# A change to a kernel

A Trainium2 kernel in raw Bass for eight cores. Each change is traced through the code before it is run; then its result is given, and at the end why.

## The inputs

The reference program's inputs, by name, type and shape, before any split over the cores:

~~~text
x: float32 [16, 512, 384]
adj: float32 [16, 512, 512]
L0_gnn_Wq: float32 [384, 384]
L0_gnn_Wk: float32 [384, 384]
L0_gnn_Wv: float32 [384, 384]
L0_gnn_bv: float32 [384]
L0_gnn_Wo: float32 [384, 384]
L0_gnn_bo: float32 [384]
L1_gnn_Wq: float32 [384, 384]
L1_gnn_bq: float32 [384]
L1_gnn_Wk: float32 [384, 384]
L1_gnn_bk: float32 [384]
L1_gnn_Wv: float32 [384, 384]
L1_gnn_bv: float32 [384]
L1_gnn_beta: float32 []
~~~

## The kernel

This version passes the check below. Parts that the changes do not touch are left out, as marked.

~~~python
from contextlib import ExitStack
from concourse import mybir
F32 = mybir.dt.float32
F32R = mybir.dt.float32r
ALU = mybir.AluOpType
ACT = mybir.ActivationFunctionType
P = 128
CORES = 8
ALL_GRAPHS = 16
B = ALL_GRAPHS // CORES
N, D, H = 512, 384, 12
HD = D // H
GH = P // HD
G = H // GH
C = N // P
HALF = N // 2
BLOCKS = 2 * G
WAVES = G * C
SLOTS_OF_UNIT = GH * WAVES
HELD = 2
RING = 3
WORK = 4
MASKED = -9000000000000000.0
LN_EPS = 1e-5
BIG = 3.0e38
DMA = 16
PIECES = 9
FIRST_PIECES, SECOND_PIECES = 3, 6
ONE = 2
PARTS = {"x": 1, "q": 1, "k": 2, "v": 2, "n": 1, "w": 1, "r": 1}
FREED_AFTER = {"t": 1, "x": 2, "q": 2, "k": 3, "v": 3, "n": 2, "r": 2, "w": 2}
FIRST_STEPS = [("q", 0), ("k", 0), 0, 1, 2, 3]
SCHEDULES = {
# ... lines 34 to 48 left out
        ("k", "next", 0, 32), ("v", "next", 0, 35), ("v", "next", 1, 36), ("v", "next", 2, 39),
        ("q", "next", 1, 39), ("v", "next", 3, 42), ("k", "next", 1, 45)],
    (1, 1): [
        ("n", "post", 0, 7), ("n", "post", 1, 8), ("n", "post", 2, 9), ("n", "post", 3, 11),
        ("q", "own", 2, 14), ("k", "own", 2, 16), ("n", "own", 0, 46), ("n", "own", 1, 46)],
}
ON_DVE = {
    (0, 0): (2, 5, 7, 14, 20, 23, 27, 29, 35, 36, 42, 43),
    (0, 1): (2, 3, 13, 16, 21, 25, 28, 31, 32, 39, 46),
    (1, 0): (1, 3, 6, 7, 10, 12, 17, 22, 27, 28, 31, 32, 38, 39, 44, 45),
    (1, 1): (4, 7, 14, 17, 22, 26, 30, 31, 33, 35, 36, 39, 40, 43, 44, 45),
}
SPLIT_ATTENDED = (12, 13, 14)
BIAS_SLOTS = (36, 40, 44, 47)
NORM_SLOT = (21, 14)
NORMED_SLOT = (23, 24)
WEIGH_AT = (4, 4, 4, 4)
O_COPY_AT = 6
UNITS = tuple(ON_DVE)
class Unit:
    def __init__(self, layer, graph):
        self.layer, self.graph = layer, graph
    def before(self):
        return Unit(self.layer, self.graph - 1) if self.graph or not self.layer else Unit(0, B - 1)
LAST = Unit(1, B - 1)
class Signal:
    def __init__(self, sem, layer0=1, layer1=None):
        self.sem = sem
        self.per = (layer0, layer0 if layer1 is None else layer1)
    def at(self, unit, count):
        return unit.graph * self.per[unit.layer] + unit.layer * B * self.per[0] + count
    def begun(self, unit, count):
        return self.at(unit, count) > 0
def is_last(unit):
    return unit.layer == LAST.layer and unit.graph == LAST.graph
def place(t):
    wave, h = t // GH, t % GH
    block = wave // 2
    return block, block // 2, block % 2, wave % 2, h
def two_layer_graph_attention(nc, x, x_turned, adj, wq0, wk0, wv0, bv0, wo0, bo0,
                              wq1, bq1, wk1, bk1, wv1, bv1, beta, out):
    with ExitStack() as ctx:
        def sb(name, shape, dt=F32):
            return ctx.enter_context(nc.sbuf_tensor(name, [P] + shape, dt))
        def signal(name, layer0=1, layer1=None):
            return Signal(ctx.enter_context(nc.semaphore(name)), layer0, layer1)
# ... lines 95 to 115 left out
        xT_lo = sb("xT_lo", [G, N], F32R)
        attT_hi, attT_lo = xT_hi, xT_lo
        qk = sb("qk", [2, 4, N], F32R)
        v_sb = sb("v_sb", [G, C, P])
        minus_s = sb("minus_s", [HELD, GH, N])
        probs = minus_s
        probsT = sb("probsT", [2, GH, C, HALF])
        minus_max = sb("minus_max", [RING, 2, GH])
        sums = sb("sums", [RING, 2, GH])
        live_row = sb("live_row", [C, H])
        rinv = sb("rinv", [C, H])
        oT = sb("oT", [G, N])
        stats = sb("stats", [C, 6])
# ... lines 129 to 131 left out
        ps_s = ctx.enter_context(nc.psum_tensor("ps_s", [P, GH, N], F32))
        ps_work = ctx.enter_context(nc.psum_tensor("ps_work", [P, WORK, N], F32))
# ... lines 134 to 139 left out
        w_pool_hi, w_pool_out = signal("w_pool_hi"), signal("w_pool_out")
# ... lines 141 to 143 left out
        xT_next_hi = signal("xT_next_hi")
        xin_loaded = [signal(f"xin_loaded{i}") for i in range(B)]
        raw_loaded = signal("raw_loaded", 2 * DMA)
        scored = signal("scored", SLOTS_OF_UNIT)
        maxed = signal("maxed", SLOTS_OF_UNIT)
        expd = signal("expd", SLOTS_OF_UNIT)
        turned = signal("turned", SLOTS_OF_UNIT)
        turned_out_act, turned_out_dve = signal("turned_out_act"), signal("turned_out_dve")
        o_ready, o_out = signal("o_ready", BLOCKS), signal("o_out", BLOCKS)
        inverting = signal("inverting", 3 * BLOCKS, 0)
        inverted = signal("inverted", BLOCKS)
        spread_out = signal("spread_out", G, 0)
        bias_masked = signal("bias_masked", 0, C)
        bias_out = signal("bias_out", C)
# ... lines 158 to 173 left out
        def nodes(t, unit):
            return t[unit.graph].rearrange("(c p) d -> p c d", p=P)
        def features(t):
            return t.rearrange("(t p) n -> p t n", p=P)
        def wide(tile):
            return tile.rearrange("p (t n) -> p t n", t=G)
        first_raw = probsT[:].rearrange("p b h c q -> p (b h c q)")
        xT_raw = wide(first_raw[:, 0:G * N])
        v_raw = wide(first_raw[:, G * N:G * N + G * D])
        xT_next_raw = wide(scratch[:].rearrange("p c d -> p (c d)"))
        q_raw = wide(x_rows[:, 1].rearrange("p c d -> p (c d)")[:, 0:G * D])
        k_raw = wide(oT[:].rearrange("p g n -> p (g n)")[:, 0:G * D])
        one, rest, every = slice(0, P), slice(P, D), slice(0, D)
# ... lines 187 to 191 left out
        def parts_of(i):
            _, m, columns, landed, factor = pieces[i]
            hi, lo = (wo_hi[:], wo_lo[:]) if m is None else (w_hi[:, m], w_lo[:, m])
            return hi[:, :, columns], lo[:, :, columns], landed[:, :, columns], factor
# ... lines 196 to 200 left out
        def jobs_in(slot, own, post, nxt):
            whose_unit = {"own": own, "post": post, "next": nxt}
            return [(kind, whose_unit[whose], i, slot - start)
                    for kind, whose, i, start in SCHEDULES[own.layer, own.graph] if start <= slot < start + PARTS[kind]]
        def jobs_done(slot, own, post, nxt):
            return [(kind, unit, i) for kind, unit, i, part in jobs_in(slot, own, post, nxt)
                    if part == PARTS[kind] - 1]
        def first_steps():
            return [step if step in range(GH) else (step[0], Unit(0, 0), step[1]) for step in FIRST_STEPS]
        def last_jobs():
            return [("n", LAST, i) for i in range(C // 2, C)]
        def qk_parts(unit, g):
            halves = qk[:, (G * (B * unit.layer + unit.graph) + g) % 2]
            return {"q": (halves[:, 0], halves[:, 1]), "k": (halves[:, 2], halves[:, 3])}
        def two_groups_before(unit, g):
            return (unit, g - 2) if g >= 2 else (unit.before(), G + g - 2)
        def weighed_at(slot, own, post):
            if slot > 2 * GH:
                return own, slot // (2 * GH) - 1
            return None if post is None else (post, BLOCKS - 1)
        def key(kind, unit, i):
            return kind, unit.layer, unit.graph, i
        def seats():
            taken, until, holder = {}, [0] * WORK, [None] * WORK
            def take(kind, unit, i, freed):
                seat = min(range(WORK), key=lambda n: until[n])
                taken[key(kind, unit, i)] = seat, holder[seat]
                until[seat], holder[seat] = freed, (kind, unit, i)
            for n, step in enumerate(first_steps()):
                if not isinstance(step, int):
                    take(*step, n - 100)
            slots_before = [0]
            def unit(own, post, nxt):
                for slot in range(SLOTS_OF_UNIT):
                    now = slots_before[0] + slot
                    take("t", own, slot, now + FREED_AFTER["t"])
                    weighed = weighed_at(slot, own, post)
                    if slot % (2 * GH) == WEIGH_AT[0] and weighed is not None:
                        take("o", *weighed, now - WEIGH_AT[0] + O_COPY_AT + 0.9)
                    for kind, its_unit, i, part in jobs_in(slot, own, post, nxt):
                        if part == 0:
                            take(kind, its_unit, i, now + FREED_AFTER[kind])
                slots_before[0] += SLOTS_OF_UNIT
            units(unit)
            take("o", LAST, BLOCKS - 1, slots_before[0] + 1)
            for n, (kind, its_unit, i) in enumerate(last_jobs()):
                take(kind, its_unit, i, slots_before[0] + 2 + n)
            return taken
        def coming(slot, own, nxt):
            unit, t = (own, slot + GH) if slot + GH < SLOTS_OF_UNIT else (nxt, slot + GH - SLOTS_OF_UNIT)
            return None if unit is None else (unit, t)
        def copied_by_dve(unit, slot):
            return slot in ON_DVE[unit.layer, unit.graph]
        def turned_out(unit, t):
            place_in_order = UNITS.index((unit.layer, unit.graph))
            if t < 0:
                place_in_order, t = place_in_order - 1, t + SLOTS_OF_UNIT
            if place_in_order < 0:
                return None
            on_dve = [slot in ON_DVE[u] for u in UNITS[:place_in_order + 1] for slot in range(SLOTS_OF_UNIT)]
            on_dve = on_dve[:place_in_order * SLOTS_OF_UNIT + t + 1]
            return (turned_out_dve.sem, sum(on_dve)) if on_dve[-1] else (turned_out_act.sem, on_dve.count(False))
        seat_of = seats()
        def seat(kind, unit, i):
            return ps_work[:, seat_of[key(kind, unit, i)][0]]
        def seat_left(kind, unit, i):
            before = seat_of[key(kind, unit, i)][1]
            if before is None:
                return None
            kind, unit, i = before
            if kind == "t":
                return turned_out(unit, i)
            done = o_out if kind == "o" else job_out[kind]
            return done.sem, done.at(unit, i + 1)
        block = ctx.enter_context(nc.Block())
        @block.sync
        def _(sp):
            def load_weight(i):
                source, _, columns, landed, _ = pieces[i]
                sp.dma_start(landed[:, :, columns], features(source)[:, :, columns]).then_inc(w_loaded[i].sem, DMA)
            def load_raw_weight(i):
                if i > SECOND_PIECES:
                    sp.wait_ge(w_pool_out.sem, i - FIRST_PIECES)
                load_weight(i)
            def load_adj(unit, half):
                if bias_out.begun(unit, 2 * half):
                    sp.wait_ge(bias_out.sem, bias_out.at(unit, 2 * half))
                sp.dma_start(adj_raw, nodes(adj, unit)[:, 2 * half:2 * half + 2, :]).then_inc(raw_loaded.sem, DMA)
            def load_xin(graph):
                sp.dma_start(x_rows[:, graph], nodes(x, Unit(0, graph))).then_inc(xin_loaded[graph].sem, DMA)
            def store(unit):
                for c in range(C):
                    sp.wait_ge(normed.sem, normed.at(unit, c + 1))
                    sp.dma_start(out[unit.graph, P * c:P * c + P], x_rows[:, unit.graph, c]).then_inc(stored.sem, DMA)
            def unit(own, post, nxt):
                starting = post is None
                switching = nxt is not None and nxt.layer != own.layer
                if switching:
                    sp.wait_ge(bias_out.sem, bias_out.at(own, C))
                    load_raw_weight(6)
                if starting:
                    sp.wait_ge(w_pool_out.sem, 1)
                    sp.wait_ge(first_lo_out.sem, 1)
                    load_weight(5)
                    sp.wait_ge(v_placed.sem, v_placed.at(own, G))
                    sp.dma_start(xT_next_raw, features(x_turned[1])).then_inc(xT_next_loaded.sem, DMA)
                if switching:
                    load_raw_weight(7)
                elif nxt is not None:
                    load_adj(nxt, 0)
                if starting:
                    sp.wait_ge(w_pool_out.sem, 3)
                    load_xin(1)
                if switching:
                    load_raw_weight(8)
                if post is not None and post.layer:
                    store(post)
                if nxt is not None:
                    if switching:
                        sp.wait_ge(w_pool_out.sem, 6)
                        load_adj(nxt, 0)
                    load_adj(nxt, 1)
            first = Unit(0, 0)
            load_weight(0)
            load_weight(1)
            for t in range(G):
                sp.dma_start(xT_raw[:, t], x_turned[0, P * t:P * t + P]).then_inc(xT_loaded[t].sem, DMA)
            load_adj(first, 0)
            for i in (2, 3, 4):
                load_weight(i)
            sp.dma_start(bv_row[:, 0, :], bv0.partition_broadcast(P)).then_inc(setup_loaded.sem, DMA)
            sp.dma_start(bv_row[:, 1, :], bv1.partition_broadcast(P)).then_inc(setup_loaded.sem, DMA)
            sp.dma_start(bo_row[:], bo0.partition_broadcast(P)).then_inc(setup_loaded.sem, DMA)
            sp.dma_start(beta_col[:], beta.partition_broadcast(P)).then_inc(setup_loaded.sem, DMA)
            sp.dma_start(bq_col[:], bq1.rearrange("(g p) -> p g", p=P),
                         allow_slow_non_contiguous=True).then_inc(setup_loaded.sem, DMA)
            sp.dma_start(bk_col[:], bk1.rearrange("(g p) -> p g", p=P),
                         allow_slow_non_contiguous=True).then_inc(setup_loaded.sem, DMA)
            load_adj(first, 1)
            load_xin(0)
            units(unit)
            store(LAST)
            sp.wait_ge(stored.sem, B * C * DMA)
        @block.gpsimd
        def _(pool):
            def factors(which, columns):
                return factor_col[:, which, None, None].to_broadcast([P, G, columns])
            def split_weight(i):
                hi, lo, landed, factor = parts_of(i)
                n = i - FIRST_PIECES
                pool.wait_ge(w_loaded[i].sem, DMA)
                if i >= SECOND_PIECES:
                    read_by = job_ready["vqk"[i - SECOND_PIECES]]
# ... lines 354 to 383 left out
            def att_lo_part(unit, g):
                pool.wait_ge(att_hi_out.sem, att_hi_out.at(unit, g + 1))
                pool.tensor_tensor(attT_lo[:, g, :], oT[:, g, :], attT_hi[:, g, :].bitcast(F32),
                                   ALU.subtract).then_inc(att_lo_out.sem, 1)
# ... lines 388 to 417 left out
            def unit(own, post, nxt):
                switching = nxt is not None and nxt.layer != own.layer
                if post is None:
                    for c in range(2, C):
                        make_bias(own, c)
                    for g in range(2):
                        place_values(own, g)
                place_values(own, 2)
                if post is None:
                    split_weight(5)
                    add_output_bias(own)
                    split_next_x(own)
                elif post.layer == 0:
                    pool.wait_ge(v_placed.sem, v_placed.at(own, G))
                    for g in range(G):
                        spread_inverse(post, g)
                    if switching:
                        split_weight(6)
                    for g in range(G):
                        att_lo_part(post, g)
                    if switching:
                        split_weight(7)
                else:
                    add_residual(post, range(C))
                if post is not None:
                    invert_deviation(post, 1, slice(0, C))
                if switching:
                    pool.wait_ge(normed.sem, normed.at(post, C))
                    split_weight(8)
                    add_output_bias(own)
                if nxt is not None:
                    for c in range(C):
                        make_bias(nxt, c)
                    place_values(nxt, 0)
                    place_values(nxt, 1)
# ... lines 453 to 470 left out
        def _(pe):
# ... lines 472 to 478 left out
            def cols(tile, *at):
                lead, (a, b) = at[:-1], at[-1]
                return lambda t: tile[(slice(None), *lead, t, slice(a, b))]
# ... lines 482 to 493 left out
            def job(kind, unit, i, part, ps_job):
                of = PARTS[kind]
                w, xT = (w_hi, w_lo), (xT_hi, xT_lo)
                if kind == "x":
                    if i == 0:
                        pe.wait_ge(normed.sem, normed.at(Unit(0, unit.graph), C))
                    for c in range(C):
                        mm = pe.transpose(ps_job[:, P * c:P * c + P], x_rows[:, unit.graph, c, P * i:P * i + P],
                                          ident[:])
                elif kind in "qk":
                    m = "qk".index(kind)
                    if kind == "q" and i == unit.layer == unit.graph == 0:
                        mm = first_query_product(ps_job)
                    else:
                        pe.wait_ge(job_out["x"].sem, job_out["x"].at(unit, G))
                        if unit.layer or i:
                            pe.wait_ge(w_pool_out.sem, 5 + m if unit.layer else 1 + m)
                        else:
                            pe.wait_ge(first_lo_out.sem, 1 + m)
                        mm = products(ps_job, [cols(t, m, (P * i, P * i + P)) for t in w],
                                      [cols(t, (0, N)) for t in xT], part, of)
                elif kind == "v":
                    if i == 0 and part == 0:
                        pe.wait_ge(job_out["x"].sem, job_out["x"].at(unit, G))
                        weights_split, count = (w_pool_out, 4) if unit.layer else (first_lo_out, 3)
                        pe.wait_ge(weights_split.sem, count)
                    mm = products(ps_job[:, 0:D], [cols(t, (P * i, P * i + P)) for t in xT],
                                  [cols(t, 2, (0, D)) for t in w], part, of)
                elif kind == "n":
                    if i % 2 == 0:
                        pe.wait_ge(o_out.sem, o_out.at(unit, BLOCKS - 1 + i // 2))
                    for g in range(G):
                        mm = pe.transpose(ps_job[:, P * g:P * g + P], oT[:, g, P * i:P * i + P], ident[:])
                elif kind == "r":
                    pe.wait_ge(spread_out.sem, spread_out.at(unit, i + 1))
                    for c in range(C):
                        mm = pe.transpose(ps_job[:, P * c:P * c + P], spread[:, i, P * c:P * c + P], ident[:])
                elif kind == "w":
                    if i == 0:
                        pe.wait_ge(w_pool_out.sem, 3)
                        pe.wait_ge(att_lo_out.sem, att_lo_out.at(unit, G))
                    mm = products(ps_job[:, 0:D], [cols(t, (P * i, P * i + P)) for t in (attT_hi, attT_lo)],
                                  [cols(t, (0, D)) for t in (wo_hi, wo_lo)], part, of)
                if part == of - 1:
                    mm.then_inc(job_ready[kind].sem, 1)
            def wait_for_seat(kind, unit, i):
                left = seat_left(kind, unit, i)
                if left is not None:
                    pe.wait_ge(*left)
# ... lines 543 to 546 left out
            def score(unit, wave):
                g, c = wave // C, wave % C
                if c == 0:
                    pe.wait_ge(job_out["q"].sem, job_out["q"].at(unit, g + 1))
                    pe.wait_ge(job_out["k"].sem, job_out["k"].at(unit, g + 1))
                parts = qk_parts(unit, g)
                for term, (i, j) in enumerate(((0, 0), (1, 0), (0, 1))):
                    for h in range(GH):
                        t, rows = GH * wave + h, slice(HD * h, HD * h + HD)
                        if term == 0 and maxed.begun(unit, t - GH + 1):
                            pe.wait_ge(maxed.sem, maxed.at(unit, t - GH + 1))
                        mm = pe.matmul(ps_s[:, h, :], parts["q"][i][rows, P * c:P * c + P], parts["k"][j][rows],
                                       start=(term == 0), stop=(term == 2), tile_position=(HD * h, 0))
                        if term == 2:
                            mm.then_inc(scored.sem, 1)
            def turn(unit, t):
                wait_for_seat("t", unit, t)
                pe.wait_ge(expd.sem, expd.at(unit, t + 1))
                to = seat("t", unit, t)
                for kc in range(C):
                    mm = pe.transpose(to[:, P * kc:P * kc + P], probs[:, t // GH % HELD, t % GH, P * kc:P * kc + P],
                                      ident[:])
                mm.then_inc(turned.sem, 1)
            def weigh_values(unit, b, kc):
                g, half = b // 2, b % 2
                if half == 0 and kc == 0:
                    pe.wait_ge(v_placed.sem, v_placed.at(unit, g + 1))
                if kc == 0:
                    end = 2 * GH * (b + 1)
                    for t in {copied_by_dve(unit, t): t for t in range(end - 2 * GH, end)}.values():
                        pe.wait_ge(*turned_out(unit, t))
                    wait_for_seat("o", unit, b)
                to = seat("o", unit, b)
                for h in range(GH):
                    mm = pe.matmul(to[HD * h:HD * h + HD, HALF * half:HALF * half + HALF],
                                   v_sb[:, g, kc, HD * h:HD * h + HD], probsT[:, b % 2, h, kc, :],
                                   start=(kc == 0), stop=(kc == C - 1))
                if kc == C - 1:
                    mm.then_inc(o_ready.sem, 1)
            def unit(own, post, nxt):
                for slot in range(SLOTS_OF_UNIT):
                    scoring = coming(slot, own, nxt)
                    if scoring is not None and slot % GH == 0:
                        score(scoring[0], scoring[1] // GH)
                    turn(own, slot)
                    weighed = weighed_at(slot, own, post)
                    if weighed is not None:
                        for kc in [kc for kc, at in enumerate(WEIGH_AT) if at == slot % (2 * GH)]:
                            weigh_values(*weighed, kc)
                    for todo in jobs_in(slot, own, post, nxt):
                        side_job(*todo)
# ... lines 598 to 610 left out
        def _(act):
            def split_weight(i):
                hi, _, landed, factor = parts_of(i)
                act.wait_ge(w_loaded[i].sem, DMA)
                act.activation(hi, landed, ACT.Copy, scale=factor).then_inc(first_hi_out.sem, 1)
            def job(kind, unit, i):
                if kind not in "xqkv":
                    return
                ps_job = seat(kind, unit, i)
                act.wait_ge(job_ready[kind].sem, job_ready[kind].at(unit, i + 1))
                if kind == "v":
                    if i == 0 and v_placed.begun(unit, 0):
                        act.wait_ge(v_placed.sem, v_placed.at(unit, 0))
                        post = unit.before().before()
                        if post.layer:
                            act.wait_ge(summed.sem, summed.at(post, C))
                        elif post.graph >= 0:
                            act.wait_ge(job_ready["r"].sem, job_ready["r"].at(post, G))
                    act.activation(v_new[:, i, :], ps_job[:, 0:D], ACT.Copy).then_inc(job_out["v"].sem, 1)
                    return
                if kind == "x":
                    act.activation(xT_hi[:, i, :], ps_job, ACT.Copy).then_inc(job_hi[kind].sem, 1)
                    return
                covered_unit, covered = two_groups_before(unit, i)
                if scored.begun(covered_unit, GH * C * (covered + 1)):
                    act.wait_ge(scored.sem, scored.at(covered_unit, GH * C * (covered + 1)))
                hi = qk_parts(unit, i)[kind][0]
                if unit.layer:
                    col = (bq_col if kind == "q" else bk_col)[:, i:i + 1]
                    done = act.activation(hi, ps_job, ACT.Identity, bias=col)
                else:
                    done = act.activation(hi, ps_job, ACT.Copy)
                done.then_inc(job_hi[kind].sem, 1)
            def att_hi_part(unit, own, g):
                act.wait_ge(job_ready["k"].sem, job_ready["k"].at(own, G))
                act.wait_ge(job_out["r"].sem, job_out["r"].at(unit, g + 1))
                act.activation(attT_hi[:, g, :], oT[:, g, :], ACT.Copy).then_inc(att_hi_out.sem, 1)
            def exponentials(unit, t):
                b, _, _, c, h = place(t)
                if t % (2 * GH) == 0:
                    if inverted.begun(unit, b - RING + 1):
                        act.wait_ge(inverted.sem, inverted.at(unit, b - RING + 1))
                act.wait_ge(maxed.sem, maxed.at(unit, t + 1))
                act.activation(probs[:, t // GH % HELD, h, :], minus_s[:, t // GH % HELD, h, :], ACT.Exp,
                               bias=minus_max[:, b % RING, c, h:h + 1], scale=-1.0,
                               accum_out=sums[:, b % RING, c, h:h + 1]).then_inc(expd.sem, 1)
            def turned_copy(unit, t):
                b, _, _, c, h = place(t)
                if o_ready.begun(unit, b - 1):
                    act.wait_ge(o_ready.sem, o_ready.at(unit, b - 1))
                act.wait_ge(turned.sem, turned.at(unit, t + 1))
                act.activation(probsT[:, b % 2, h, :, P * c:P * c + P], seat("t", unit, t).rearrange("p (c q) -> p c q", c=C),
                               ACT.Copy).then_inc(turned_out_act.sem, 1)
            def o_copy(unit, b):
                g, half = b // 2, b % 2
                before = unit.before()
                act.wait_ge(o_ready.sem, o_ready.at(unit, b + 1))
                if before.layer and g == 0:
                    act.wait_ge(job_ready["n"].sem, job_ready["n"].at(before, 2 * half + 2))
                elif not before.layer and half == 0 and att_lo_out.begun(before, g + 1):
                    act.wait_ge(att_lo_out.sem, att_lo_out.at(before, g + 1))
                cols = slice(HALF * half, HALF * half + HALF)
                act.activation(oT[:, g, cols], seat("o", unit, b)[:, cols], ACT.Copy).then_inc(o_out.sem, 1)
            def unit(own, post, nxt):
                for slot in range(SLOTS_OF_UNIT):
                    if slot:
                        for todo in jobs_done(slot - 1, own, post, nxt):
                            job(*todo)
                    if post is not None and post.layer == 0 and slot in SPLIT_ATTENDED:
                        att_hi_part(post, own, SPLIT_ATTENDED.index(slot))
                    if slot % (2 * GH) == O_COPY_AT:
                        if slot > 2 * GH:
                            o_copy(own, slot // (2 * GH) - 1)
                        elif post is not None:
                            o_copy(post, BLOCKS - 1)
                    if not copied_by_dve(own, slot):
                        turned_copy(own, slot)
                    scoring = coming(slot, own, nxt)
                    if scoring is not None:
                        exponentials(*scoring)
            split_weight(0)
            split_weight(1)
            for t in range(G):
                act.wait_ge(xT_loaded[t].sem, DMA)
                act.activation(xT_hi[:, t, :], xT_raw[:, t, :], ACT.Copy).then_inc(xT_first_hi.sem, 1)
            split_weight(2)
            for step in first_steps():
                if isinstance(step, int):
                    exponentials(Unit(0, 0), step)
                else:
                    job(*step)
            act.wait_ge(first_lo_out.sem, 3)
            act.wait_ge(w_pool_out.sem, 2)
            act.wait_ge(setup_scaled.sem, 1)
            units(unit)
            o_copy(LAST, BLOCKS - 1)
        @block.vector
        def _(dve):
            def carry_wait():
                dve.sem_inc(waits_carried.sem, 1)
# ... lines 711 to 715 left out
            def finish_bias(unit, c):
                dve.wait_ge(bias_masked.sem, bias_masked.at(unit, c + 1))
                dve.scalar_tensor_tensor(bias[:, c, :], adj_raw[:, c % 2, :], beta_col[:, 0:1], bias[:, c, :], ALU.mult,
                                         ALU.add).then_inc(bias_out.sem, 1)
            def maxima(unit, t):
                b, g, half, c, h = place(t)
                if h == 0 and g == 0:
                    dve.wait_ge(bias_out.sem, bias_out.at(unit, 2 * half + c + 1))
                dve.wait_ge(scored.sem, scored.at(unit, t + 1))
                carry_wait()
                dve.tensor_tensor_reduce(minus_s[:, t // GH % HELD, h, :], ps_s[:, h, :],
                                         bias[:, 2 * half + c, :], -1.0, BIG, ALU.add, ALU.min,
                                         minus_max[:, b % RING, c, h:h + 1]).then_inc(maxed.sem, 1)
            def invert(unit, b):
                g, half = b // 2, b % 2
                at = (slice(None), slice(2 * half, 2 * half + 2), slice(GH * g, GH * g + GH))
                dve.wait_ge(expd.sem, expd.at(unit, 2 * GH * (b + 1)))
                before = unit.before()
                if b == 0 and not before.layer and before.graph >= 0:
                    dve.wait_ge(spread_out.sem, spread_out.at(before, G))
                s, m = sums[:, b % RING], minus_max[:, b % RING]
                if unit.layer:
                    dve.reciprocal(rinv[at], s).then_inc(inverted.sem, 1)
                    return
                dve.reciprocal(rinv[at], s).then_inc(inverting.sem, 1)
                dve.tensor_scalar(live_row[at], s, float(N), None, ALU.is_equal).then_inc(inverting.sem, 1)
                dve.wait_ge(inverting.sem, inverting.at(unit, 3 * b + 2))
                dve.scalar_tensor_tensor(live_row[at], m, 0.0, live_row[at], ALU.is_equal,
                                         ALU.mult).then_inc(inverting.sem, 1)
                dve.wait_ge(inverting.sem, inverting.at(unit, 3 * b + 3))
                dve.tensor_scalar(live_row[at], live_row[at], -1.0, 1.0, ALU.mult, ALU.add)\
                    .then_inc(inverted.sem, 1)
            def turned_copy(unit, t):
                b, _, _, c, h = place(t)
                if o_ready.begun(unit, b - 1):
                    dve.wait_ge(o_ready.sem, o_ready.at(unit, b - 1))
                dve.wait_ge(turned.sem, turned.at(unit, t + 1))
                dve.tensor_copy(probsT[:, b % 2, h, :, P * c:P * c + P],
                                seat("t", unit, t).rearrange("p (c q) -> p c q", c=C)).then_inc(turned_out_dve.sem, 1)
            def row_stats(unit, c):
                dve.wait_ge(summed.sem, summed.at(unit, c + 1))
                dve.bn_stats(stats[:, c, :], x_rows[:, unit.graph, c, :]).then_inc(stats_out.sem, 1)
            def job(kind, unit, i):
                if kind == "v":
                    return
                ps_job = seat(kind, unit, i)
                if kind in job_hi:
                    dve.wait_ge(job_hi[kind].sem, job_hi[kind].at(unit, i + 1))
                    hi, lo = (xT_hi[:, i, :], xT_lo[:, i, :]) if kind == "x" else qk_parts(unit, i)[kind]
                    if kind in "qk" and unit.layer:
                        col = (bq_col if kind == "q" else bk_col)[:, i:i + 1]
                        done = dve.scalar_tensor_tensor(lo, ps_job, col, hi.bitcast(F32), ALU.add, ALU.subtract)
                    else:
                        done = dve.tensor_tensor(lo, ps_job, hi.bitcast(F32), ALU.subtract)
                    done.then_inc(job_out[kind].sem, 1)
                    return
                dve.wait_ge(job_ready[kind].sem, job_ready[kind].at(unit, i + 1))
                if kind == "n":
                    if i % 2 == 0:
                        dve.wait_ge(inverted.sem, inverted.at(unit, BLOCKS - 1 + i // 2))
                    if i == 0:
                        dve.wait_ge(v_placed.sem, v_placed.at(unit, G if is_last(unit) else 2 * G))
                    dve.tensor_tensor(out_rows[:, i, :].rearrange("p (h d) -> p h d", h=H),
                                      ps_job[:, 0:D].rearrange("p (h d) -> p h d", h=H),
                                      rinv[:, i, :, None].to_broadcast([P, H, HD]),
                                      ALU.mult).then_inc(job_out["n"].sem, 1)
                    if i and not is_last(unit):
                        row_stats(unit, i - 1)
                elif kind == "r":
                    if i == G - 1:
                        dve.wait_ge(o_out.sem, o_out.at(unit, BLOCKS))
                    dve.tensor_tensor(oT[:, i, :], ps_job, oT[:, i, :], ALU.mult).then_inc(job_out["r"].sem, 1)
                elif kind == "w":
                    if i == 0:
                        dve.wait_ge(bo_added.sem, bo_added.at(unit, 1))
                    rows = x_rows[:, unit.graph, i, :]
                    dve.tensor_tensor(rows, ps_job[:, 0:D], rows, ALU.add).then_inc(summed.sem, 1)
                    row_stats(unit, i)
            def layer_norm_mean(unit, first, end):
                dve.wait_ge(stats_out.sem, stats_out.at(unit, end))
                carry_wait()
                for c in range(first, end):
                    dve.bn_aggr(mean_var[:, c, :], stats[:, c, :]).then_inc(mean_out.sem, 1)
                dve.wait_ge(mean_out.sem, mean_out.at(unit, end))
                dve.tensor_scalar(var_eps[:, first:end], mean_var[:, first:end, 1], LN_EPS, None, ALU.add)\
                    .then_inc(var_out.sem, 1)
# ... lines 802 to 810 left out
            def unit(own, post, nxt):
                for slot in range(SLOTS_OF_UNIT):
                    if slot % (2 * GH) == C:
                        if slot > 2 * GH:
                            invert(own, slot // (2 * GH) - 1)
                        elif post is not None:
                            invert(post, BLOCKS - 1)
                    scoring = coming(slot, own, nxt)
                    if scoring is not None:
                        maxima(*scoring)
                    if copied_by_dve(own, slot):
                        turned_copy(own, slot)
                    if slot:
                        for todo in jobs_done(slot - 1, own, post, nxt):
                            job(*todo)
                    if nxt is not None and nxt.layer and slot in BIAS_SLOTS:
                        finish_bias(nxt, BIAS_SLOTS.index(slot))
                    if post is not None:
                        if slot == NORM_SLOT[post.layer]:
                            if post.layer:
                                row_stats(post, C - 1)
                            layer_norm_mean(post, 0, C)
                        if 0 <= slot - NORMED_SLOT[post.layer] < C:
                            layer_norm(post, slot - NORMED_SLOT[post.layer])
# ... lines 835 to 860 left out
_INS = ["x", "x_turned", "adj", "L0_gnn_Wq", "L0_gnn_Wk", "L0_gnn_Wv", "L0_gnn_bv", "L0_gnn_Wo", "L0_gnn_bo",
        "L1_gnn_Wq", "L1_gnn_bq", "L1_gnn_Wk", "L1_gnn_bk", "L1_gnn_Wv", "L1_gnn_bv", "L1_gnn_beta"]
_TRANSPOSED = ("L0_gnn_Wq", "L0_gnn_Wk", "L0_gnn_Wv", "L0_gnn_Wo")
_SPLIT = ("x", "x_turned", "adj")
def kernel(**inputs):
# ... lines 866 to 871 left out
    for name in _INS:
# ... lines 873 to 879 left out
        args.append(nc.dram_tensor(f"in_{name}_dram", shape, _mybir.dt.from_np(a.dtype), kind="ExternalInput").ap())
    o = nc.dram_tensor("out_0_dram", (B, N, D), F32, kind="ExternalOutput").ap()
# ... lines 882 to 885 left out
~~~

## The check

Each version is built for the chip and then run in the instruction-level simulator with its race detector on. The run must end, and the outputs must be finite and agree with the reference within bounds. A version can fail by a data race, a semaphore race, a deadlock, NaN or inf, wrong values, a read of memory that it has not written, or a refusal by the build. The simulator fills memory that was never written with NaN and refuses most reads of bytes that still belong to an earlier tile.

## Change 1, to the kernel above

~~~diff
--- before.py
+++ after.py
@@ -52,19 +52,14 @@
         ("n", "post", 0, 7), ("n", "post", 1, 8), ("n", "post", 2, 9), ("n", "post", 3, 11),
         ("q", "own", 2, 14), ("k", "own", 2, 16), ("n", "own", 0, 46), ("n", "own", 1, 46)],
 }
-ON_DVE = {
-    (0, 0): (2, 5, 7, 14, 20, 23, 27, 29, 35, 36, 42, 43),
-    (0, 1): (2, 3, 13, 16, 21, 25, 28, 31, 32, 39, 46),
-    (1, 0): (1, 3, 6, 7, 10, 12, 17, 22, 27, 28, 31, 32, 38, 39, 44, 45),
-    (1, 1): (4, 7, 14, 17, 22, 26, 30, 31, 33, 35, 36, 39, 40, 43, 44, 45),
-}
 SPLIT_ATTENDED = (12, 13, 14)
 BIAS_SLOTS = (36, 40, 44, 47)
 NORM_SLOT = (21, 14)
 NORMED_SLOT = (23, 24)
-WEIGH_AT = (4, 4, 4, 4)
-O_COPY_AT = 6
-UNITS = tuple(ON_DVE)
+WEIGH_AT = (5, 5, 5, 5)
+O_COPY_AT = 7
+HEADS = ((2, 3, 0, 1), (0, 1, 2, 3))
+SWAPPED = 2
 class Unit:
     def __init__(self, layer, graph):
         self.layer, self.graph = layer, graph
@@ -82,9 +77,15 @@
 def is_last(unit):
     return unit.layer == LAST.layer and unit.graph == LAST.graph
 def place(t):
-    wave, h = t // GH, t % GH
-    block = wave // 2
-    return block, block // 2, block % 2, wave % 2, h
+    wave = t // GH
+    block, c = wave // 2, wave % 2
+    return block, block // 2, block % 2, c, HEADS[c][t % GH]
+def swapped_on_dve(unit, t):
+    return t % GH < SWAPPED and not (is_last(unit) and t // (2 * GH) == BLOCKS - 1)
+def swaps_until(unit, t):
+    return sum(swapped_on_dve(unit, n) for n in range(t))
+def turns_until(unit, t):
+    return t - swaps_until(unit, t)
 def two_layer_graph_attention(nc, x, x_turned, adj, wq0, wk0, wv0, bv0, wo0, bo0,
                               wq1, bq1, wk1, bk1, wv1, bv1, beta, out):
     with ExitStack() as ctx:
@@ -119,7 +120,8 @@
         v_sb = sb("v_sb", [G, C, P])
         minus_s = sb("minus_s", [HELD, GH, N])
         probs = minus_s
-        probsT = sb("probsT", [2, GH, C, HALF])
+        probsT = sb("probsT", [2, C, 2, GH, C, HD])
+        swapped = sb("swapped", [2, C, 2 * SWAPPED, C, HD])
         minus_max = sb("minus_max", [RING, 2, GH])
         sums = sb("sums", [RING, 2, GH])
         live_row = sb("live_row", [C, H])
@@ -147,8 +149,10 @@
         scored = signal("scored", SLOTS_OF_UNIT)
         maxed = signal("maxed", SLOTS_OF_UNIT)
         expd = signal("expd", SLOTS_OF_UNIT)
-        turned = signal("turned", SLOTS_OF_UNIT)
-        turned_out_act, turned_out_dve = signal("turned_out_act"), signal("turned_out_dve")
+        turned = signal("turned", SLOTS_OF_UNIT // 2)
+        turned_out = signal("turned_out", SLOTS_OF_UNIT // 2)
+        swap_out = signal("swap_out", SLOTS_OF_UNIT // 2)
+        moved = [signal(f"moved{i}", G * C * C * DMA) for i in range(2)]
         o_ready, o_out = signal("o_ready", BLOCKS), signal("o_out", BLOCKS)
         inverting = signal("inverting", 3 * BLOCKS, 0)
         inverted = signal("inverted", BLOCKS)
@@ -177,7 +181,7 @@
             return t.rearrange("(t p) n -> p t n", p=P)
         def wide(tile):
             return tile.rearrange("p (t n) -> p t n", t=G)
-        first_raw = probsT[:].rearrange("p b h c q -> p (b h c q)")
+        first_raw = probsT[:].rearrange("p b a e h c q -> p (b a e h c q)")
         xT_raw = wide(first_raw[:, 0:G * N])
         v_raw = wide(first_raw[:, G * N:G * N + G * D])
         xT_next_raw = wide(scratch[:].rearrange("p c d -> p (c d)"))
@@ -233,7 +237,8 @@
             def unit(own, post, nxt):
                 for slot in range(SLOTS_OF_UNIT):
                     now = slots_before[0] + slot
-                    take("t", own, slot, now + FREED_AFTER["t"])
+                    if not swapped_on_dve(own, slot):
+                        take("t", own, slot, now + FREED_AFTER["t"])
                     weighed = weighed_at(slot, own, post)
                     if slot % (2 * GH) == WEIGH_AT[0] and weighed is not None:
                         take("o", *weighed, now - WEIGH_AT[0] + O_COPY_AT + 0.9)
@@ -249,17 +254,6 @@
         def coming(slot, own, nxt):
             unit, t = (own, slot + GH) if slot + GH < SLOTS_OF_UNIT else (nxt, slot + GH - SLOTS_OF_UNIT)
             return None if unit is None else (unit, t)
-        def copied_by_dve(unit, slot):
-            return slot in ON_DVE[unit.layer, unit.graph]
-        def turned_out(unit, t):
-            place_in_order = UNITS.index((unit.layer, unit.graph))
-            if t < 0:
-                place_in_order, t = place_in_order - 1, t + SLOTS_OF_UNIT
-            if place_in_order < 0:
-                return None
-            on_dve = [slot in ON_DVE[u] for u in UNITS[:place_in_order + 1] for slot in range(SLOTS_OF_UNIT)]
-            on_dve = on_dve[:place_in_order * SLOTS_OF_UNIT + t + 1]
-            return (turned_out_dve.sem, sum(on_dve)) if on_dve[-1] else (turned_out_act.sem, on_dve.count(False))
         seat_of = seats()
         def seat(kind, unit, i):
             return ps_work[:, seat_of[key(kind, unit, i)][0]]
@@ -269,7 +263,7 @@
                 return None
             kind, unit, i = before
             if kind == "t":
-                return turned_out(unit, i)
+                return turned_out.sem, turned_out.at(unit, turns_until(unit, i + 1))
             done = o_out if kind == "o" else job_out[kind]
             return done.sem, done.at(unit, i + 1)
         block = ctx.enter_context(nc.Block())
@@ -292,34 +286,53 @@
                 for c in range(C):
                     sp.wait_ge(normed.sem, normed.at(unit, c + 1))
                     sp.dma_start(out[unit.graph, P * c:P * c + P], x_rows[:, unit.graph, c]).then_inc(stored.sem, DMA)
+            def move_block(unit, b):
+                if is_last(unit) and b == BLOCKS - 1:
+                    return
+                sp.wait_ge(swap_out.sem, swap_out.at(unit, swaps_until(unit, 2 * GH * (b + 1))))
+                if o_ready.begun(unit, b - 1):
+                    sp.wait_ge(o_ready.sem, o_ready.at(unit, b - 1))
+                to = probsT[:, b % 2].rearrange("p a e h c q -> p a (e h c q)")
+                for a in range(C):
+                    for kq in range(C):
+                        sp.dma_start(to[HD * kq:HD * kq + HD, a, SWAPPED * P:3 * SWAPPED * P],
+                                     swapped[HD * a:HD * a + HD, b % 2, kq].rearrange("p h c q -> p (h c q)"))\
+                            .then_inc(moved[b % 2].sem, DMA)
             def unit(own, post, nxt):
                 starting = post is None
                 switching = nxt is not None and nxt.layer != own.layer
-                if switching:
-                    sp.wait_ge(bias_out.sem, bias_out.at(own, C))
-                    load_raw_weight(6)
                 if starting:
                     sp.wait_ge(w_pool_out.sem, 1)
                     sp.wait_ge(first_lo_out.sem, 1)
                     load_weight(5)
+                move_block(own, 0)
+                if starting:
                     sp.wait_ge(v_placed.sem, v_placed.at(own, G))
                     sp.dma_start(xT_next_raw, features(x_turned[1])).then_inc(xT_next_loaded.sem, DMA)
                 if switching:
-                    load_raw_weight(7)
+                    sp.wait_ge(bias_out.sem, bias_out.at(own, C))
+                    load_raw_weight(6)
                 elif nxt is not None:
                     load_adj(nxt, 0)
+                move_block(own, 1)
                 if starting:
                     sp.wait_ge(w_pool_out.sem, 3)
                     load_xin(1)
                 if switching:
+                    load_raw_weight(7)
+                move_block(own, 2)
+                if switching:
                     load_raw_weight(8)
+                move_block(own, 3)
                 if post is not None and post.layer:
                     store(post)
+                if switching:
+                    sp.wait_ge(w_pool_out.sem, 6)
+                    load_adj(nxt, 0)
+                move_block(own, 4)
                 if nxt is not None:
-                    if switching:
-                        sp.wait_ge(w_pool_out.sem, 6)
-                        load_adj(nxt, 0)
                     load_adj(nxt, 1)
+                move_block(own, 5)
             first = Unit(0, 0)
             load_weight(0)
             load_weight(1)
@@ -551,11 +564,12 @@
                     pe.wait_ge(job_out["k"].sem, job_out["k"].at(unit, g + 1))
                 parts = qk_parts(unit, g)
                 for term, (i, j) in enumerate(((0, 0), (1, 0), (0, 1))):
-                    for h in range(GH):
-                        t, rows = GH * wave + h, slice(HD * h, HD * h + HD)
+                    for t in range(GH * wave, GH * wave + GH):
+                        h = place(t)[-1]
+                        rows = slice(HD * h, HD * h + HD)
                         if term == 0 and maxed.begun(unit, t - GH + 1):
                             pe.wait_ge(maxed.sem, maxed.at(unit, t - GH + 1))
-                        mm = pe.matmul(ps_s[:, h, :], parts["q"][i][rows, P * c:P * c + P], parts["k"][j][rows],
+                        mm = pe.matmul(ps_s[:, t % GH, :], parts["q"][i][rows, P * c:P * c + P], parts["k"][j][rows],
                                        start=(term == 0), stop=(term == 2), tile_position=(HD * h, 0))
                         if term == 2:
                             mm.then_inc(scored.sem, 1)
@@ -573,13 +587,15 @@
                     pe.wait_ge(v_placed.sem, v_placed.at(unit, g + 1))
                 if kc == 0:
                     end = 2 * GH * (b + 1)
-                    for t in {copied_by_dve(unit, t): t for t in range(end - 2 * GH, end)}.values():
-                        pe.wait_ge(*turned_out(unit, t))
+                    pe.wait_ge(turned_out.sem, turned_out.at(unit, turns_until(unit, end)))
+                    if not (is_last(unit) and b == BLOCKS - 1):
+                        pe.wait_ge(moved[b % 2].sem, moved[b % 2].at(unit, C * C * DMA * (b // 2 + 1)))
                     wait_for_seat("o", unit, b)
                 to = seat("o", unit, b)
                 for h in range(GH):
                     mm = pe.matmul(to[HD * h:HD * h + HD, HALF * half:HALF * half + HALF],
-                                   v_sb[:, g, kc, HD * h:HD * h + HD], probsT[:, b % 2, h, kc, :],
+                                   v_sb[:, g, kc, HD * h:HD * h + HD],
+                                   probsT[:, b % 2, :, :, h, kc, :].rearrange("p a e q -> p e a q"),
                                    start=(kc == 0), stop=(kc == C - 1))
                 if kc == C - 1:
                     mm.then_inc(o_ready.sem, 1)
@@ -588,7 +604,8 @@
                     scoring = coming(slot, own, nxt)
                     if scoring is not None and slot % GH == 0:
                         score(scoring[0], scoring[1] // GH)
-                    turn(own, slot)
+                    if not swapped_on_dve(own, slot):
+                        turn(own, slot)
                     weighed = weighed_at(slot, own, post)
                     if weighed is not None:
                         for kc in [kc for kc, at in enumerate(WEIGH_AT) if at == slot % (2 * GH)]:
@@ -651,16 +668,16 @@
                     if inverted.begun(unit, b - RING + 1):
                         act.wait_ge(inverted.sem, inverted.at(unit, b - RING + 1))
                 act.wait_ge(maxed.sem, maxed.at(unit, t + 1))
-                act.activation(probs[:, t // GH % HELD, h, :], minus_s[:, t // GH % HELD, h, :], ACT.Exp,
+                act.activation(probs[:, t // GH % HELD, t % GH, :], minus_s[:, t // GH % HELD, t % GH, :], ACT.Exp,
                                bias=minus_max[:, b % RING, c, h:h + 1], scale=-1.0,
                                accum_out=sums[:, b % RING, c, h:h + 1]).then_inc(expd.sem, 1)
             def turned_copy(unit, t):
                 b, _, _, c, h = place(t)
                 if o_ready.begun(unit, b - 1):
                     act.wait_ge(o_ready.sem, o_ready.at(unit, b - 1))
-                act.wait_ge(turned.sem, turned.at(unit, t + 1))
-                act.activation(probsT[:, b % 2, h, :, P * c:P * c + P], seat("t", unit, t).rearrange("p (c q) -> p c q", c=C),
-                               ACT.Copy).then_inc(turned_out_act.sem, 1)
+                act.wait_ge(turned.sem, turned.at(unit, turns_until(unit, t + 1)))
+                act.activation(probsT[:, b % 2, :, c, h], seat("t", unit, t).rearrange("p (c a q) -> p a c q", c=C, a=C),
+                               ACT.Copy).then_inc(turned_out.sem, 1)
             def o_copy(unit, b):
                 g, half = b // 2, b % 2
                 before = unit.before()
@@ -683,7 +700,7 @@
                             o_copy(own, slot // (2 * GH) - 1)
                         elif post is not None:
                             o_copy(post, BLOCKS - 1)
-                    if not copied_by_dve(own, slot):
+                    if not swapped_on_dve(own, slot):
                         turned_copy(own, slot)
                     scoring = coming(slot, own, nxt)
                     if scoring is not None:
@@ -719,11 +736,11 @@
                                          ALU.add).then_inc(bias_out.sem, 1)
             def maxima(unit, t):
                 b, g, half, c, h = place(t)
-                if h == 0 and g == 0:
+                if t % GH == 0 and g == 0:
                     dve.wait_ge(bias_out.sem, bias_out.at(unit, 2 * half + c + 1))
                 dve.wait_ge(scored.sem, scored.at(unit, t + 1))
                 carry_wait()
-                dve.tensor_tensor_reduce(minus_s[:, t // GH % HELD, h, :], ps_s[:, h, :],
+                dve.tensor_tensor_reduce(minus_s[:, t // GH % HELD, t % GH, :], ps_s[:, t % GH, :],
                                          bias[:, 2 * half + c, :], -1.0, BIG, ALU.add, ALU.min,
                                          minus_max[:, b % RING, c, h:h + 1]).then_inc(maxed.sem, 1)
             def invert(unit, b):
@@ -745,13 +762,14 @@
                 dve.wait_ge(inverting.sem, inverting.at(unit, 3 * b + 3))
                 dve.tensor_scalar(live_row[at], live_row[at], -1.0, 1.0, ALU.mult, ALU.add)\
                     .then_inc(inverted.sem, 1)
-            def turned_copy(unit, t):
-                b, _, _, c, h = place(t)
-                if o_ready.begun(unit, b - 1):
-                    dve.wait_ge(o_ready.sem, o_ready.at(unit, b - 1))
-                dve.wait_ge(turned.sem, turned.at(unit, t + 1))
-                dve.tensor_copy(probsT[:, b % 2, h, :, P * c:P * c + P],
-                                seat("t", unit, t).rearrange("p (c q) -> p c q", c=C)).then_inc(turned_out_dve.sem, 1)
+            def swap(unit, t):
+                b, _, _, c, _ = place(t)
+                if t % (2 * GH) == 0 and moved[b % 2].begun(unit, C * C * DMA * (b // 2)):
+                    dve.wait_ge(moved[b % 2].sem, moved[b % 2].at(unit, C * C * DMA * (b // 2)))
+                dve.wait_ge(expd.sem, expd.at(unit, t + 1))
+                dve.transpose(swapped[:, b % 2, :, SWAPPED * c + t % GH].rearrange("p k c q -> p c k q"),
+                              probs[:, t // GH % HELD, t % GH, :].rearrange("p (c k q) -> p c k q", c=C, k=C))\
+                    .then_inc(swap_out.sem, 1)
             def row_stats(unit, c):
                 dve.wait_ge(summed.sem, summed.at(unit, c + 1))
                 dve.bn_stats(stats[:, c, :], x_rows[:, unit.graph, c, :]).then_inc(stats_out.sem, 1)
@@ -815,11 +833,13 @@
                             invert(own, slot // (2 * GH) - 1)
                         elif post is not None:
                             invert(post, BLOCKS - 1)
+                    if slot % GH == 0:
+                        for t in range(slot, slot + GH):
+                            if swapped_on_dve(own, t):
+                                swap(own, t)
                     scoring = coming(slot, own, nxt)
                     if scoring is not None:
                         maxima(*scoring)
-                    if copied_by_dve(own, slot):
-                        turned_copy(own, slot)
                     if slot:
                         for todo in jobs_done(slot - 1, own, post, nxt):
                             job(*todo)
~~~

### Trace

1. Hunks in order.
- ON_DVE and UNITS go; WEIGH_AT becomes 5, O_COPY_AT 7; HEADS and SWAPPED=2 are new.
- `place` permutes heads per c. `swapped_on_dve`, `swaps_until` and `turns_until` are new.
- probsT becomes [2,4,2,4,4,32]; `swapped` [2,4,4,4,32] is new.
- Semaphores: `turned`, `turned_out` and `swap_out` count 24 per unit, `moved[2]` 768 per unit.
- Seats: only turned slots take a "t" seat.
- SP: `move_block` issues 16 DMAs per block; load order changes.
- PE: ps_s bank is t%4, row tile is h; weigh waits `turned_out` and `moved`; rhs is strided.
- ACT: probs indexed by t%4; `turned_copy` has a new layout and does all turned slots.
- DVE: `turned_copy` goes, `swap` comes; maxima indexes by t%4.

2. Is the swapped data in the right place? Input keys are c*128+k*32+r. A 32x32 block transpose gives, at partition 32a+r and block (c,k), element j = probs[query 32a+j, key 128c+32k+r]. It is stored at swapped[32a+r, k, slot, c, j]. The DMA sends partitions 32a.. of plane k to partitions 32k.. of plane a. So probsT[32k+r, a, e, h, c, j] holds key 128c+32k+r and query 32a+j. This is the transposed probability wanted.

3. Do the head slots agree? The DMA target is flat 256:768 of (e h c q). Each head is 128 elements, so e*4+h is 2..5: (0,2), (0,3), (1,0), (1,1). Source slots are 2c+t%4. c=0 gives heads HEADS[0][0..1]=2,3 in slots 0,1; c=1 gives heads 0,1 in slots 2,3. They match. ACT writes (0,0), (0,1), (1,2), (1,3), flat 0,1,6,7, disjoint from the DMA.

4. ACT layout: PE writes seat column 128kc+q. The view `"p (c a q) -> p a c q"` meets probsT[:, b%2, :, c, h] of shape [P,4,4,32]. The rhs `"p a e q -> p e a q"` streams e*128+a*32+q, which is 256 columns matching the output half. Each of these views has a partition dim and three free dims.

5. PSUM banks: ps_s bank t%4 now receives different row tiles in alternate waves (bank 0: tile 2, then tile 0). Different row tiles of one tiling mode must not write one bank and quadrant at once. Within a wave all three terms of one bank use one h. Between waves `pe.wait_ge(maxed.sem, maxed.at(unit, t - GH + 1))` waits for the reader of t-4, which itself waited for `scored`. Ordered.

6. minus_s reuse: maxima(t+8) runs at DVE slot t+4. swap(t) was issued at slot t or t-1, before maxima(t+4), whose `maxed` PE waits for before the score of t+8, and maxima(t+8) waits for that score's `scored`. For a turned t, the scores of t+8's wave are issued on PE after turn(t), and matmuls complete in program order. ACT's exp(t+8) waits for maxed(t+9), behind the swap. The swap's own read waits `expd.at(unit, t + 1)`, produced at ACT slot t-4. Ordered.

7. `swapped` reuse: swap of block b at slot 8b waits moved[b%2] at 256*(b//2). For b=0, unit 0 gives 0 and no wait; b=4 gives 512, blocks 0 and 2. In unit 1, b=0 gives 768 and b=1 gives 768, the previous unit's blocks 4 and 5. Right.

8. probsT overwritten by DMA: move b waits o_ready count b-1, so block b-2 is weighed. For b=0 in a later unit that is count 5 of the previous one, block 4. PE waits moved at 256*(b//2+1), the full 16x16 sum. Can block b+2's increments satisfy this? Move b+2 waits for block b's o_ready, after PE's wait. No.

9. First use of probsT as xT_raw and v_raw (2688 of 4096 elements of half 0): move 0 waits swap_out 4, which needs swap(5), hence exp(5), in ACT's `units`, after `first_lo_out` 3 and `w_pool_out` 2. ACT's own raw reads precede it. The low-part readers are partly left out; the printed waits are those that guard ACT's write.

10. SP deadlock, unit (0,0): move 0 (DVE slot 4), v_placed, adj, move 1, w_pool_out 3, move 2, 3, 4, then `load_adj(nxt, 1)`, waiting for bias_out 2 of the next graph. Pool makes that bias; its body is left out. Move 5 is needed only at the next PE slot 5 and DVE slot 8. No printed line closes a cycle.

11. Unit (0,1): load 7 waits w_pool_out 4; load 8 waits 5, needing att_lo parts (ACT slots 12 to 14) and layer-0 q products, which precede scoring of g=2 at slot 28. Move 3 is needed at PE slot 37 and DVE slot 40. w_pool_out 6 needs `normed` of post, DVE slots 23 to 26; move 4 is needed at slot 45. load_adj(nxt,1) needs finish_bias(1) at DVE slot 40, which needs adj half 0, loaded before move 4. DVE slot 44 then needs half 1; move 4 asks only for swaps at slots 32 and 36. No cycle.

12. Units (1,0) and (1,1): in (1,0), adj 0 follows move 0 and adj 1 follows move 4, with bias_out 2 from slot 40. In (1,1), store(post) follows move 3 and waits for layer_norm slots 24 to 27; move 4 is needed at 45. Clear.

13. Last block: no swap, no move. turns_until(LAST,48)=5*4+8=28, equal to ACT's increments. Its writes over previously DMA'd heads wait for o_ready of block 3, after PE's moved wait. `("n","own",0,46)` waits o_out 5, now ACT slot 47. That o_copy precedes turned_copy(47), and ACT slot 46 needs only turn(46), issued before the job. Seats: t45 in A, o in B, t46 in C, n0 in D, n1 in A (t45 copied at ACT 45), t47 in C (t46). No cycle.

14. Post's block 5: weighed at slot 5, copied at ACT slot 7. n post 2 at PE slot 9 needs o_out 6. ACT slot 7 needs exp(10), whose maxima is at DVE slot 6 ahead of jobs. Fine. The r, w schedules of other units are partly left out.

15. Softmax columns: sums and minus_max still use the real h; probs, minus_s and ps_s use t%4 in maxima, exp, turn and swap alike. The bias wait moved to t%4==0, the wave's first slot. Correct.

16. Legality: the DVE transpose is SBUF to SBUF in 32x32 blocks, as the Trainium skill's VectorE page allows; the skill does not say whether three free dims are accepted. The DMAs take partitions in dim 0 only, with 512 contiguous elements, as its DMA page asks.

17. Space: `swapped` adds 2*4*4*4*32*4 = 16384 bytes per partition; probsT stays 8192 elements. The tiles visible in the printed lines come to about 85 KB before it, so it fits under roughly 208 KiB unless the omitted tiles are large.

18. Weighing: no ordering or index fault follows from the printed lines. The riskiest new access is the DMA write into probsT, closed by the `o_ready` wait in `move_block` and the full-count `moved` wait in `weigh_values`. Residual risk lies in the 4-D transpose operand and in omitted Pool waits. The forecast is a pass.

Verdict before the run: it passes the check (chance of passing: 77 in 100).

### Result

The version passed the check.

## Why change 1 passed

A near version failed with a semaphore race:

~~~text
SemaphoreRace: SP (I-95) increments semaphore 132:moved from 256 to 272 and is not ordered after PE (I-932)'s wait for it >= 256, which can be met by SP (I-74) (incremented it to 16), SP (I-75) (incremented it to 32), SP (I-76) (incremented it to 48), SP (I-77) (incremented it to 64), SP (I-78) (incremented it to 80), SP (I-79) (incremented it to 96), SP (I-80) (incremented it to 112), SP (I-81) (incremented it to 128), SP (I-82) (incremented it to 144), SP (I-83) (incremented it to 160), SP (I-84) (incremented it to 176), SP (I-85) (incremented it to 192), SP (I-86) (incremented it to 208), SP (I-87) (incremented it to 224), SP (I-88) (incremented it to 240), SP (I-89) (incremented it to 25 [cut]
~~~

From that version to this one (the hunks that bear on the fault; one other is left out):

~~~diff
--- before.py
+++ after.py
@@ -153,5 +153,5 @@
         turned_out = signal("turned_out", SLOTS_OF_UNIT // 2)
         swap_out = signal("swap_out", SLOTS_OF_UNIT // 2)
-        moved = signal("moved", BLOCKS * C * C * DMA)
+        moved = [signal(f"moved{i}", G * C * C * DMA) for i in range(2)]
         o_ready, o_out = signal("o_ready", BLOCKS), signal("o_out", BLOCKS)
         inverting = signal("inverting", 3 * BLOCKS, 0)
@@ -300,5 +298,5 @@
                         sp.dma_start(to[HD * kq:HD * kq + HD, a, SWAPPED * P:3 * SWAPPED * P],
                                      swapped[HD * a:HD * a + HD, b % 2, kq].rearrange("p h c q -> p (h c q)"))\
-                            .then_inc(moved.sem, DMA)
+                            .then_inc(moved[b % 2].sem, DMA)
             def unit(own, post, nxt):
                 starting = post is None
@@ -591,5 +589,6 @@
                     end = 2 * GH * (b + 1)
                     pe.wait_ge(turned_out.sem, turned_out.at(unit, turns_until(unit, end)))
-                    pe.wait_ge(moved.sem, moved.at(unit, C * C * DMA * min(b + 1, moved_blocks(unit))))
+                    if not (is_last(unit) and b == BLOCKS - 1):
+                        pe.wait_ge(moved[b % 2].sem, moved[b % 2].at(unit, C * C * DMA * (b // 2 + 1)))
                     wait_for_seat("o", unit, b)
                 to = seat("o", unit, b)
@@ -766,6 +765,6 @@
             def swap(unit, t):
                 b, _, _, c, _ = place(t)
-                if t % (2 * GH) == 0 and moved.begun(unit, C * C * DMA * (b - 1)):
-                    dve.wait_ge(moved.sem, moved.at(unit, C * C * DMA * (b - 1)))
+                if t % (2 * GH) == 0 and moved[b % 2].begun(unit, C * C * DMA * (b // 2)):
+                    dve.wait_ge(moved[b % 2].sem, moved[b % 2].at(unit, C * C * DMA * (b // 2)))
                 dve.wait_ge(expd.sem, expd.at(unit, t + 1))
                 dve.transpose(swapped[:, b % 2, :, SWAPPED * c + t % GH].rearrange("p k c q -> p c k q"),
~~~

The easiest break is the completion count of the two-buffer DMA pipeline. Each block's move is 16 DMAs of 16, so 256. In `move_block`, the wait `if o_ready.begun(unit, b - 1)` does not exist for block 1 of the first unit, because the count is 0. SP may therefore issue block 1's DMAs before PE has passed its wait for block 0. In later trips the wait is there, but it covers only the weighing of block b-2, so with one semaphore block b's DMAs would still not be ordered after PE's wait for block b-1.

The near version had one `moved`. The message shows SP (I-95) raising it from 256 to 272. That is the seventeenth increment of 16, so block 1's first DMA. It is not ordered after PE (I-932)'s wait for 256. For DMA increments like these, one that a wait does not count must be ordered after that wait or after the increments that the wait counts, and this one is ordered after neither. The Trainium skill's DMA page gives the chip's side: with two DMAs in flight on one semaphore, the later one's early engine completions can fill the earlier one's count.

Here `.then_inc(moved[b % 2].sem, DMA)` gives each buffer its own semaphore. The next increment of `moved[0]` is block 2's. That move waits for `o_ready` 1, which PE raises only after its wait for 256. DVE is covered too: `swap` waits for block b-2's count, and block b's move waits for `swap_out` of block b, which DVE raises after that wait.

The trace in hindsight. The forecast was right, and step 8 decided it: block b+2's move waits for block b's `o_ready`, so its increments cannot meet PE's wait.

Step 11 is false in "asks only for swaps at slots 32 and 36": move 4 also waits for `o_ready` count 3 of the unit. Step 13 is false in "needs only turn(46)": `turned_copy(46)` also waits for `o_ready` count 4. Neither extra wait closes a cycle.

Steps 9, 10, 14 and 17 rested partly on left-out lines. The pass settles for the checker the doubts about build space, the transpose's free dims and a deadlock; a chip run is not run.

To carry over. When DMAs for alternating buffers count completions on a semaphore, check that the next increments of each semaphore are ordered after every wait for its previous count, or after the increments that such a wait counts. A wait that only covers the block two back does not order them on a semaphore shared by both buffers, and in the first trips a `begun` guard drops even that wait.
